# A change to a kernel

A Trainium2 kernel in Tile. Each change is traced through the code before it is run; then its result is given, and at the end why.

## The reference

~~~python
import numpy as np
import jax
import jax.numpy as jnp
def _softmax(x, axis=-1):
    return jax.nn.softmax(x, axis=axis)
def _gelu(x):
    return jax.nn.gelu(x, approximate=True)
def _silu(x):
    return jax.nn.silu(x)
def _sigmoid(x):
    return jax.nn.sigmoid(x)
def _layernorm(x, axis=-1, eps=1e-05):
    m = jnp.mean(x, axis=axis, keepdims=True)
    v = jnp.var(x, axis=axis, keepdims=True)
    return (x - m) / jnp.sqrt(v + eps)
def _scatter_add(tgt, idx, src, axis=0):
    return tgt.at[idx].add(src)
def _segment_sum(src, seg, n):
    return jax.ops.segment_sum(src, seg, n)
kernel_name = 'mk_sandwich_d1_jaxref_r4_2d3a0d'
def setup_inputs(seed: int=0):
    np.random.seed(seed)
    _w = jnp.asarray
    def _L0_attn_setup():
        import jax, jax.numpy as jnp
        import numpy as np
        D_MODEL = 512
        NHEAD = 16
        HEAD_DIM = D_MODEL // NHEAD
        B, L = (4, 1024)
        LN_EPS = 1e-05
        def _decay_lambda(beta):
            tiny = jnp.finfo(jnp.float32).tiny
            return jnp.clip(1.0 - jnp.power(2.0, -beta), tiny, 1.0 - 1e-09)
        def _retention_scan(v, lam):
            v_t = jnp.moveaxis(v, 1, 0)
            lam_b = lam[None, :, None]
            def step(state, vt):
                state = lam_b * state + vt
                return (state, state)
            init = jnp.zeros_like(v_t[0])
            _, out = jax.lax.scan(step, init, v_t)
            return jnp.moveaxis(out, 0, 1)
        def _layernorm(y, gamma, beta):
            mu = jnp.mean(y, axis=-1, keepdims=True)
            var = jnp.mean(jnp.square(y - mu), axis=-1, keepdims=True)
            return (y - mu) * jax.lax.rsqrt(var + LN_EPS) * gamma + beta
        key = jax.random.key(seed)
        ks = jax.random.split(key, 8)
        s = 1.0 / np.sqrt(D_MODEL)
        x = jax.random.normal(ks[0], (B, L, D_MODEL), dtype=jnp.float32)
        Wq = jax.random.uniform(ks[1], (D_MODEL, D_MODEL), jnp.float32, -s, s)
        Wv = jax.random.uniform(ks[2], (D_MODEL, D_MODEL), jnp.float32, -s, s)
        Wo = jax.random.uniform(ks[3], (D_MODEL, D_MODEL), jnp.float32, -s, s)
        Wg = jax.random.uniform(ks[4], (D_MODEL, D_MODEL), jnp.float32, -s, s)
        ln_gamma = jnp.ones((D_MODEL,), jnp.float32)
        ln_beta = jnp.zeros((D_MODEL,), jnp.float32)
        beta = 5.0 + 1.0 * (jnp.arange(NHEAD, dtype=jnp.float32) / float(NHEAD))
        return {'x': x, 'Wq': Wq, 'Wv': Wv, 'Wo': Wo, 'Wg': Wg, 'ln_gamma': ln_gamma, 'ln_beta': ln_beta, 'beta': beta}
    _L0_attn_in = _L0_attn_setup()
    def _L0_ffn_setup():
        import jax, jax.numpy as jnp
        import numpy as np
        B, S, H, I = (1, 64, 512, 1536)
        def _quantized_matmul(x, w, scale):
            wq = w.astype(jnp.float8_e4m3fn).astype(x.dtype)
            y = jnp.einsum('bsi,io->bso', x, wq)
            return y * scale
        key = jax.random.key(seed)
        ks = jax.random.split(key, 7)
        return {'x': jax.random.normal(ks[0], (B, S, H), dtype=jnp.float32), 'gate_w': jax.random.normal(ks[1], (H, I), dtype=jnp.float32) * 0.02, 'up_w': jax.random.normal(ks[2], (H, I), dtype=jnp.float32) * 0.02, 'down_w': jax.random.normal(ks[3], (I, H), dtype=jnp.float32) * 0.02, 'gate_scale': jax.random.uniform(ks[4], (I,), dtype=jnp.float32, minval=0.5, maxval=1.5), 'up_scale': jax.random.uniform(ks[5], (I,), dtype=jnp.float32, minval=0.5, maxval=1.5), 'down_scale': jax.random.uniform(ks[6], (H,), dtype=jnp.float32, minval=0.5, maxval=1.5)}
    _L0_ffn_in = _L0_ffn_setup()
    _d = {'L0_attn_x': _L0_attn_in['x'], 'L0_attn_Wq': _L0_attn_in['Wq'], 'L0_attn_Wv': _L0_attn_in['Wv'], 'L0_attn_Wo': _L0_attn_in['Wo'], 'L0_attn_Wg': _L0_attn_in['Wg'], 'L0_attn_ln_gamma': _L0_attn_in['ln_gamma'], 'L0_attn_ln_beta': _L0_attn_in['ln_beta'], 'L0_attn_beta': _L0_attn_in['beta'], 'L0_ffn_gate_w': _L0_ffn_in['gate_w'], 'L0_ffn_up_w': _L0_ffn_in['up_w'], 'L0_ffn_down_w': _L0_ffn_in['down_w'], 'L0_ffn_gate_scale': _L0_ffn_in['gate_scale'], 'L0_ffn_up_scale': _L0_ffn_in['up_scale'], 'L0_ffn_down_scale': _L0_ffn_in['down_scale']}
    _x0 = _d['L0_attn_x']
    _d['L0_attn_x'] = jax.random.normal(jax.random.fold_in(jax.random.key(seed), 1), (4, 1024, 512), dtype=_x0.dtype)
    del _x0
    return _d
def reference(L0_attn_x, L0_attn_Wq, L0_attn_Wv, L0_attn_Wo, L0_attn_Wg, L0_attn_ln_gamma, L0_attn_ln_beta, L0_attn_beta, L0_ffn_gate_w, L0_ffn_up_w, L0_ffn_down_w, L0_ffn_gate_scale, L0_ffn_up_scale, L0_ffn_down_scale):
    def _L0_attn_ref(x, Wq, Wv, Wo, Wg, ln_gamma, ln_beta, beta):
        import jax, jax.numpy as jnp
        import numpy as np
        D_MODEL = 512
        NHEAD = 16
        HEAD_DIM = D_MODEL // NHEAD
        B, L = (4, 1024)
        LN_EPS = 1e-05
        def _decay_lambda(beta):
            tiny = jnp.finfo(jnp.float32).tiny
            return jnp.clip(1.0 - jnp.power(2.0, -beta), tiny, 1.0 - 1e-09)
        def _retention_scan(v, lam):
            v_t = jnp.moveaxis(v, 1, 0)
            lam_b = lam[None, :, None]
            def step(state, vt):
                state = lam_b * state + vt
                return (state, state)
            init = jnp.zeros_like(v_t[0])
            _, out = jax.lax.scan(step, init, v_t)
            return jnp.moveaxis(out, 0, 1)
        def _layernorm(y, gamma, beta):
            mu = jnp.mean(y, axis=-1, keepdims=True)
            var = jnp.mean(jnp.square(y - mu), axis=-1, keepdims=True)
            return (y - mu) * jax.lax.rsqrt(var + LN_EPS) * gamma + beta
        Bsz, Ls, D = x.shape
        lam = _decay_lambda(beta)
        q = (x @ Wq.T).reshape(Bsz, Ls, NHEAD, HEAD_DIM)
        v = (x @ Wv.T).reshape(Bsz, Ls, NHEAD, HEAD_DIM)
        ret = _retention_scan(v, lam)
        out = (q * ret).reshape(Bsz, Ls, D)
        out = _layernorm(out, ln_gamma, ln_beta)
        g = jax.nn.silu(x @ Wg.T)
        out = out * g
        return out @ Wo.T
    def _L0_ffn_ref(x, gate_w, up_w, down_w, gate_scale, up_scale, down_scale):
        import jax, jax.numpy as jnp
        import numpy as np
        B, S, H, I = (1, 64, 512, 1536)
        def _quantized_matmul(x, w, scale):
            wq = w.astype(jnp.float8_e4m3fn).astype(x.dtype)
            y = jnp.einsum('bsi,io->bso', x, wq)
            return y * scale
        gate = jax.nn.silu(_quantized_matmul(x, gate_w, gate_scale))
        up = _quantized_matmul(x, up_w, up_scale)
        fuse = gate * up
        return _quantized_matmul(fuse, down_w, down_scale)
    x = L0_attn_x
    x = x + _layernorm(_L0_attn_ref(_layernorm(x, axis=-1), L0_attn_Wq, L0_attn_Wv, L0_attn_Wo, L0_attn_Wg, L0_attn_ln_gamma, L0_attn_ln_beta, L0_attn_beta), axis=-1)
    x = x + _layernorm(_L0_ffn_ref(_layernorm(x, axis=-1), L0_ffn_gate_w, L0_ffn_up_w, L0_ffn_down_w, L0_ffn_gate_scale, L0_ffn_up_scale, L0_ffn_down_scale), axis=-1)
    return x
~~~

## The kernel

This version passes the check below.

~~~python
import math
from contextlib import ExitStack
import concourse.bass as bass
import concourse.tile as tile
from concourse import mybir
from concourse.bass import ds, ts
from concourse.masks import make_identity
from concourse._compat import with_exitstack
F32 = mybir.dt.float32
I32 = mybir.dt.int32
F32R = mybir.dt.float32r
F8 = mybir.dt.float8e4
AF = mybir.ActivationFunctionType
ALU = mybir.AluOpType
P = 128
EPS = 1e-5
TINY = 2.0**-126
@with_exitstack
def retention_ffn_sandwich(
    ctx: ExitStack,
    tc: tile.TileContext,
    x: bass.AP,
    wqT: bass.AP,
    wvT: bass.AP,
    woT: bass.AP,
    wgT: bass.AP,
    gamma: bass.AP,
    lnb: bass.AP,
    beta: bass.AP,
    gate_w: bass.AP,
    up_w: bass.AP,
    down_w: bass.AP,
    gate_s: bass.AP,
    up_s: bass.AP,
    down_s: bass.AP,
    out: bass.AP,
    seq: int,
):
    nc = tc.nc
    NT, D = x.shape
    I = gate_w.shape[1]
    NC = D // P
    NI = I // P
    TB = 512
    NS = TB // P
    NB = NT // TB
    const = ctx.enter_context(tc.tile_pool(name="const", bufs=1))
    wpool = ctx.enter_context(tc.tile_pool(name="weights", bufs=1))
    xpool = ctx.enter_context(tc.tile_pool(name="x", bufs=2 * NS))
    big = ctx.enter_context(tc.tile_pool(name="big", bufs=1))
    work = ctx.enter_context(tc.tile_pool(name="work", bufs=2))
    small = ctx.enter_context(tc.tile_pool(name="small", bufs=3))
    dram = ctx.enter_context(tc.tile_pool(name="dram", bufs=2 * NS, space=bass.MemoryType.DRAM))
    ps_a = ctx.enter_context(tc.tile_pool(name="ps_a", bufs=2, space=bass.MemoryType.PSUM))
    ps_f = ctx.enter_context(tc.tile_pool(name="ps_f", bufs=2, space=bass.MemoryType.PSUM))
    ps_d = ctx.enter_context(tc.tile_pool(name="ps_d", bufs=1, space=bass.MemoryType.PSUM))
    class InOrder:
        def __init__(self, engine):
            self.engine = engine
        def __getattr__(self, name):
            op = getattr(self.engine, name)
            return lambda *args, **kwargs: tc.keep_in_program_order(op(*args, **kwargs))
    pe, dve, act, pool, sp = (
        InOrder(e) for e in (nc.tensor, nc.vector, nc.scalar, nc.gpsimd, nc.sync)
    )
    def load_x(t, s, queues):
        xt = xpool.tile([P, D], F32, tag="x", name=f"x_{t}_{s}")
        w = D // len(queues)
        for h, queue in enumerate(queues):
            queue.dma_start(xt[:, ts(h, w)], x[ds(t * TB + s * P, P), ts(h, w)])
        return xt
    x_first = [load_x(0, s, [sp, act]) for s in range(NS)]
    def load_const(src, cols, name):
        t = const.tile([P, cols], F32, tag=name, name=name)
        act.dma_start(t, src)
        return t
    def load_square(src, name):
        w = wpool.tile([P, NC, D], F32, tag=name, name=name)
        v = src.rearrange("(c p) f -> p c f", p=P)
        for h in range(2):
            sp.dma_start(w[:, 2 * h : 2 * h + 2, :], v[:, 2 * h : 2 * h + 2, :])
        return w
    beta_sb = load_const(beta, NC, "beta_sb")
    wv_sb = load_square(wvT, "wv_sb")
    wq_sb = load_square(wqT, "wq_sb")
    gamma_sb = load_const(gamma, NC, "gamma_sb")
    lnb_sb = load_const(lnb, NC, "lnb_sb")
    gs_sb = load_const(gate_s, NI, "gs_sb")
    us_sb = load_const(up_s, NI, "us_sb")
    ds_sb = load_const(down_s.to_broadcast([P, D]), D, "ds_sb")
    gate_sb = wpool.tile([P, NC, I], F32R, tag="gate_sb", name="gate_sb")
    up_sb = wpool.tile([P, NC, I], F32R, tag="up_sb", name="up_sb")
    down_sb = wpool.tile([P, NI, D], F32R, tag="down_sb", name="down_sb")
    gate_v = gate_w.rearrange("(c p) f -> p c f", p=P)
    up_v = up_w.rearrange("(c p) f -> p c f", p=P)
    down_v = down_w.rearrange("(c p) f -> p c f", p=P)
    PW = 2 * NC * P
    pieces = []
    for h in range(NI // 2):
        pieces += [
            (gate_sb[:, :, ts(h, 2 * P)], gate_v[:, :, ts(h, 2 * P)]),
            (up_sb[:, :, ts(h, 2 * P)], up_v[:, :, ts(h, 2 * P)]),
            (down_sb[:, ts(h, 2), :], down_v[:, ts(h, 2), :]),
        ]
    ident = const.tile([P, P], F32, tag="ident", name="ident")
    make_identity(nc, ident)
    mean_w = const.tile([P, P], F32, tag="mean_w", name="mean_w")
    dve.memset(mean_w, 1.0 / D)
    eps_sb = const.tile([P, 1], F32, tag="eps_sb", name="eps_sb")
    dve.memset(eps_sb, EPS)
    neg_low = const.tile([P, 1], F32, tag="neg_low", name="neg_low")
    dve.memset(neg_low, -(2.0**-6))
    low_unit = const.tile([P, 1], F32, tag="low_unit", name="low_unit")
    dve.memset(low_unit, 1.5 * 2.0**14)
    neg_max = const.tile([P, 1], F32, tag="neg_max", name="neg_max")
    dve.memset(neg_max, -448.0)
    nhalf = const.tile([P, NS], F32, tag="nhalf", name="nhalf")
    dve.memset(nhalf, -0.5)
    carry = const.tile([P, NC], F32, tag="carry", name="carry")
    NF = 2 * NI
    over = const.tile([P, NF], F32, tag="over", name="over")
    lam = const.tile([P, NC], F32, tag="lam", name="lam")
    def decay():
        act.activation(lam, beta_sb, AF.Exp, scale=-math.log(2.0))
        dve.tensor_scalar(lam, lam, -1.0, 1.0, ALU.mult, ALU.add)
        dve.tensor_scalar(lam, lam, TINY, 1.0, ALU.max, ALU.min)
    def scratch(n):
        t = big.tile([P, 4, PW], F32, tag="x1n", name=f"scr_{n}", bufs=2)
        return [(t[:, 2 * j, :], t[:, 2 * j + 1, :]) for j in range(2)]
    s0, s1 = scratch(0), scratch(1)
    NFIRST = 8
    places = [(s0, s1)[n % 2][n // 2 % 2] for n in range(NFIRST)]
    places += [s1[n % 2] for n in range(len(pieces) - NFIRST)]
    freed_by = [
        max((m for m in range(n) if places[m] is places[n]), default=None)
        for n in range(len(pieces))
    ]
    def as_dst(z, n):
        return z.rearrange("p (a b) -> p a b", a=pieces[n][0].shape[1])
    def load_piece(n):
        sp.dma_start(as_dst(places[n][0], n), pieces[n][1])
    def round_weights():
        def unit(n):
            w, c = places[n]
            dve.tensor_scalar(c.bitcast(I32), w.bitcast(I32), 0x7F800000, None, ALU.bitwise_and)
            act.activation(c, c, AF.Relu, bias=neg_low)
            act.activation(c, c, AF.Identity, scale=1.5 * 2.0**20, bias=low_unit)
        def finish(n):
            w, c = places[n]
            dve.tensor_tensor(w, w, c, ALU.add)
            yield
            dve.tensor_tensor(pieces[n][0], as_dst(w, n), as_dst(c, n), ALU.subtract)
            for m in range(n + 1, len(pieces)):
                if freed_by[m] == n:
                    load_piece(m)
            yield
        unit(0)
        yield
        for n in range(len(pieces)):
            early = n + 1 < NFIRST
            if not early:
                yield from finish(n)
            if n + 1 < len(pieces):
                unit(n + 1)
                yield
            if early:
                yield from finish(n)
    rounding = round_weights()
    def rounds(n):
        for _ in range(n):
            next(rounding, None)
    def find_over():
        k = 0
        for j in range(4):
            for w in (gate_sb, up_sb, down_sb):
                v = w[:, ts(j, NI // 4), :] if w is down_sb else w[:, :, ts(j, I // 4)]
                for sign in (1.0, -1.0):
                    seen = work.tile(list(v.shape), F8, tag="tok", name=f"seen_{k}", bufs=4)
                    act.activation(
                        seen, v.bitcast(F32), AF.Relu, bias=neg_max, scale=sign,
                        accum_out=over[:, k : k + 1], saturate=False,
                    )
                    k += 1
                    yield
    search = find_over()
    def pass_over():
        total = small.tile([P, 1], F32, tag="total", name="total", bufs=1)
        dve.reduce_sum(total, over, mybir.AxisListType.X)
        po = ps_tile("over_all")
        pe.matmul(po[:, :1], mean_w, total, start=True, stop=True)
        dve.tensor_scalar(total, po[:, :1], 3e38, 3e38, ALU.mult, ALU.mult)
        dve.tensor_scalar(total, total, 0.0, None, ALU.mult)
        dve.tensor_scalar(ds_sb, ds_sb, total, None, ALU.add)
    def stats(src, mv):
        st = small.tile([P, 6], F32, tag="st", name="st")
        dve.bn_stats(st, src)
        dve.bn_aggr(mv, st)
    def rstd_in_place(var, n):
        pool.tensor_scalar(var, var, EPS, 1.0, ALU.add, ALU.mult)
        pool.tensor_tensor(var, var, nhalf[:, :n], ALU.pow)
    def moments(src):
        mv = small.tile([P, 2], F32, tag="mv", name="mv")
        stats(src, mv)
        rstd_in_place(mv[:, 1:2], 1)
        return mv
    def center_scale(dst, src, mv):
        dve.tensor_scalar(dst, src, mv[:, 0:1], mv[:, 1:2], ALU.subtract, ALU.mult)
    def project(po, w, col, parts):
        for c in range(NC):
            for h, part in enumerate(parts):
                pe.matmul(
                    po, w[:, c, ts(col, P)], part[:, c, :],
                    start=(c == 0 and h == 0), stop=(c == NC - 1 and h == len(parts) - 1),
                )
    def ps_tile(name):
        return ps_a.tile([P, TB], F32, tag="pa", name=name)
    def turn(src, name):
        pt = ps_a.tile([P, NC, P], F32, tag="pa", name=name)
        for c in range(NC):
            pe.transpose(pt[:, c, :], src[:, ts(c, P)], ident)
        return pt
    class Retention:
        def __init__(self, t, xt=None):
            self.t = t
            self.xt = xt or [load_x(t, s, [sp]) for s in range(NS)]
            self.mv = small.tile([P, NS, 2], F32, tag="mv4", name=f"mv4_{t}", bufs=2)
            self.pv, self.pq, self.ret, self.g = {}, {}, {}, {}
            self.po, self.mvo, self.x1n, self.kept = {}, {}, {}, {}
        def stats(self, s):
            stats(self.xt[s], self.mv[:, s, :])
        def rstd(self, s=None):
            if s is None:
                rstd_in_place(self.mv[:, :, 1], NS)
            else:
                rstd_in_place(self.mv[:, s, 1:2], 1)
        def new_xnT(self):
            self.xnT = big.tile([P, NC, TB], F32, tag="xnT", name=f"xnT_{self.t}")
        def norm_x(self, s):
            tag, bufs = ("tok", 4) if self.t < 2 else ("xn", 2)
            xn = work.tile([P, D], F32, tag=tag, name=f"xn_{self.t}_{s}", bufs=bufs)
            center_scale(xn, self.xt[s], self.mv[:, s, :])
            self.x1n[s] = xn
        def turn_x(self, s):
            act.copy(self.xnT[:, :, ts(s, P)], turn(self.x1n.pop(s), f"ptx_{self.t}_{s}"))
        def v(self, c):
            self.pv[c] = ps_tile(f"pv_{self.t}_{c}")
            project(self.pv[c], wv_sb, c, [self.xnT])
        def scan(self, c):
            home = big if self.t == 1 and c > 1 else work
            tag, bufs = ("fuse", 3) if home is big else ("ret", 2)
            self.ret[c] = ret = home.tile([P, TB], F32, tag=tag, name=f"ret_{self.t}_{c}", bufs=bufs)
            first = (self.t * TB) % seq == 0
            dve.tensor_tensor_scan(
                ret,
                lam[:, c : c + 1].to_broadcast([P, TB]),
                self.pv.pop(c),
                0.0 if first else carry[:, c : c + 1],
                ALU.mult,
                ALU.add,
            )
            dve.tensor_copy(carry[:, c : c + 1], ret[:, TB - 1 : TB])
        def q(self, c):
            self.pq[c] = ps_tile(f"pq_{self.t}_{c}")
            project(self.pq[c], wq_sb, c, [self.xnT])
        def y_of(self, c):
            if c == 0:
                self.y = big.tile([P, NC, TB], F32, tag="y", name=f"y_{self.t}")
                self.sum = work.tile([P, TB], F32, tag="rstd", name=f"ysum_{self.t}", bufs=1)
            y = self.y
            dve.tensor_tensor(y[:, c, :], self.pq.pop(c), self.ret.pop(c), ALU.mult)
            if c == 1:
                pool.tensor_tensor(self.sum, y[:, 0, :], y[:, 1, :], ALU.add)
            elif c > 1:
                pool.tensor_tensor(self.sum, self.sum, y[:, c, :], ALU.add)
        def mean(self):
            self.mu = ps_tile(f"mu_{self.t}")
            pe.matmul(self.mu, mean_w, self.sum, start=True, stop=True)
        def center(self):
            y = self.y
            self.sum = work.tile([P, TB], F32, tag="rstd", name=f"sqsum_{self.t}", bufs=1)
            for c in range(NC):
                dve.tensor_tensor(y[:, c, :], y[:, c, :], self.mu, ALU.subtract)
                if c == 0:
                    act.activation(self.sum, y[:, 0, :], AF.Square)
                else:
                    sq = work.tile([P, TB], F32, tag="ret", name=f"sq_{self.t}_{c}")
                    act.activation(sq, y[:, c, :], AF.Square)
                    pool.tensor_tensor(self.sum, self.sum, sq, ALU.add)
        def var(self):
            var = ps_tile(f"var_{self.t}")
            pe.matmul(var, mean_w, self.sum, start=True, stop=True)
            self.sum = work.tile([P, TB], F32, tag="rstd", name=f"rstd_{self.t}", bufs=1)
            act.activation(self.sum, var, AF.Sqrt, bias=eps_sb)
        def rstd_y(self):
            dve.reciprocal(self.sum, self.sum)
        def g_of(self, c):
            pg = ps_tile(f"pg_{self.t}_{c}")
            project(pg, wg_sb, c, [self.xnT])
            self.g[c] = work.tile([P, TB], F32, tag="sg", name=f"g_{self.t}_{c}", bufs=3)
            act.activation(self.g[c], pg, AF.Silu)
        def z(self, c):
            y = self.y
            dve.scalar_tensor_tensor(
                y[:, c, :], y[:, c, :], gamma_sb[:, c : c + 1], self.sum, ALU.mult, ALU.mult
            )
            dve.scalar_tensor_tensor(
                y[:, c, :], y[:, c, :], lnb_sb[:, c : c + 1], self.g.pop(c), ALU.add, ALU.mult
            )
        def o(self, s):
            self.po[s] = ps_tile(f"po_{self.t}_{s}")
            for c in range(NC):
                pe.matmul(
                    self.po[s], self.y[:, c, ts(s, P)], wo_sb[:, c, :],
                    start=(c == 0), stop=(c == NC - 1),
                )
        def o_moments(self, s):
            self.mvo[s] = moments(self.po[s])
        def x1_of(self, s):
            self.x1n[s] = work.tile([P, D], F32, tag="tok", name=f"x1n_{self.t}_{s}", bufs=4)
            center_scale(self.x1n[s], self.po.pop(s), self.mvo[s])
            pool.tensor_tensor(self.xt[s], self.xt[s], self.x1n[s], ALU.add)
            self.kept[s] = dram.tile([P, D], F32, tag="kept", name=f"kept_{self.t}_{s}")
            sp.dma_start(self.kept[s], self.xt[s])
        def x1_moments(self, s):
            self.mvo[s] = moments(self.xt[s])
        def x1n_of(self, s):
            center_scale(self.x1n[s], self.xt[s], self.mvo.pop(s))
        def turn_x1n(self, s):
            if s == 0:
                self.x1nT = big.tile(
                    [P, 2, NC, TB], F32R, tag="x1n", name=f"x1nT_{self.t}", bufs=2
                )
                self.pt = {}
            self.pt[s] = turn(self.x1n.pop(s), f"pt1_{self.t}_{s}")
            act.copy(self.x1nT[:, 0, :, ts(s, P)], self.pt[s])
        def rest_of(self, s):
            hi, lo = self.x1nT[:, 0, :, ts(s, P)], self.x1nT[:, 1, :, ts(s, P)]
            dve.tensor_tensor(lo, self.pt.pop(s), hi, ALU.subtract)
    class Ffn:
        def __init__(self, a):
            self.t, self.kept = a.t, a.kept
            self.parts = [a.x1nT[:, 0, :, :], a.x1nT[:, 1, :, :]]
            self.f, self.g = {}, {}
        def gate(self, i):
            pg = ps_f.tile([P, TB], F32, tag="pf", name=f"pfg_{self.t}_{i}")
            project(pg, gate_sb, i, self.parts)
            self.g[i] = work.tile([P, TB], F32, tag="sg", name=f"gate_{self.t}_{i}", bufs=3)
            act.activation(self.g[i], pg, AF.Silu, scale=gs_sb[:, i : i + 1])
        def up(self, i):
            self.pu = ps_f.tile([P, TB], F32, tag="pf", name=f"pfu_{self.t}_{i}")
            project(self.pu, up_sb, i, self.parts)
        def fuse(self, i):
            g = self.g[i]
            dve.scalar_tensor_tensor(g, self.pu, us_sb[:, i : i + 1], g, ALU.mult, ALU.mult)
            f = big.tile([P, 2, TB], F32R, tag="fuse", name=f"fuse_{self.t}_{i}", bufs=3)
            act.copy(f[:, 0, :], g)
            self.f[i] = f
        def rest(self, i):
            f = self.f[i]
            dve.tensor_tensor(f[:, 1, :], self.g.pop(i), f[:, 0, :], ALU.subtract)
        def sums(self):
            self.pds = [
                ps_d.tile([P, D], F32, tag=f"pd{s}", name=f"pd_{self.t}_{s}") for s in range(NS)
            ]
        def down(self, i, tokens=None):
            f = self.f[i]
            for s in range(NS) if tokens is None else tokens:
                for h in range(2):
                    pe.matmul(
                        self.pds[s], f[:, h, ts(s, P)], down_sb[:, i, :],
                        start=(i == 0 and h == 0), stop=(i == NI - 1 and h == 1),
                    )
        def fetch(self):
            self.x1 = []
            for s in range(NS):
                x1 = xpool.tile([P, D], F32, tag="x", name=f"x1_{self.t}_{s}")
                sp.dma_start(x1, self.kept[s])
                self.x1.append(x1)
            self.d = [None] * NS
            self.mv = small.tile([P, NS, 2], F32, tag="mv4", name=f"mvd_{self.t}", bufs=2)
        def scale(self, s):
            self.d[s] = work.tile([P, D], F32, tag="tok", name=f"d_{self.t}_{s}", bufs=4)
            dve.tensor_tensor(self.d[s], self.pds[s], ds_sb, ALU.mult)
        def stats(self, s):
            stats(self.d[s], self.mv[:, s, :])
        def rstd(self, s=None):
            if s is None:
                rstd_in_place(self.mv[:, :, 1], NS)
            else:
                rstd_in_place(self.mv[:, s, 1:2], 1)
        def norm(self, s):
            center_scale(self.d[s], self.d[s], self.mv[:, s, :])
        def shift(self, s):
            mean, rstd = self.mv[:, s, 0:1], self.mv[:, s, 1:2]
            pool.tensor_scalar(mean, mean, -1.0, 1.0, ALU.mult, ALU.mult)
            pool.tensor_tensor(mean, mean, rstd, ALU.mult)
            act.activation(self.d[s], self.d[s], AF.Identity, bias=mean, scale=rstd)
        def add(self, s, engine=pool):
            engine.tensor_tensor(self.d[s], self.d[s], self.x1[s], ALU.add)
            sp.dma_start(out[ds(self.t * TB + s * P, P), :], self.d[s])
    def warm(n):
        for _ in range(n):
            pe.matmul(idle, mean_w, mean_w, start=True, stop=True)
    idle = ps_f.tile([P, P], F32, tag="pf", name="idle")
    for n in range(4):
        load_piece(n)
    wg_sb = load_square(wgT, "wg_sb")
    a = Retention(0, x_first)
    a.new_xnT()
    warm(14)
    a.stats(0)
    a.rstd(0)
    for s in range(NS):
        if s + 1 < NS:
            a.stats(s + 1)
            a.rstd(s + 1)
        a.norm_x(s)
        a.turn_x(s)
        warm(2)
    decay()
    b = Retention(1)
    wo_sb = load_square(woT, "wo_sb")
    for c in range(NC):
        a.v(c)
        a.scan(c)
        rounds((1, 2, 2, 2)[c])
        a.q(c)
        a.y_of(c)
        rounds((3, 3, 3, 0)[c])
    a.g_of(0)
    a.mean()
    for s in range(NS):
        b.stats(s)
    b.rstd()
    a.center()
    a.g_of(1)
    a.g_of(2)
    a.var()
    rounds(4)
    for s in range(NS):
        b.norm_x(s)
    rounds(2)
    a.rstd_y()
    a.g_of(3)
    b.new_xnT()
    for s in range(NS):
        b.turn_x(s)
    a.z(0)
    a.z(1)
    b.v(0)
    b.scan(0)
    a.z(2)
    a.z(3)
    b.v(1)
    b.scan(1)
    b.v(2)
    rounds(1)
    b.scan(2)
    a.o(0)
    rounds(2)
    a.o_moments(0)
    rounds(1)
    a.x1_of(0)
    b.v(3)
    b.scan(3)
    a.o(1)
    a.x1_moments(0)
    a.o_moments(1)
    a.x1n_of(0)
    a.x1_of(1)
    rounds(1)
    a.o(2)
    a.x1_moments(1)
    a.turn_x1n(0)
    a.o_moments(2)
    a.x1n_of(1)
    a.x1_of(2)
    a.rest_of(0)
    a.o(3)
    a.x1_moments(2)
    a.turn_x1n(1)
    a.o_moments(3)
    a.x1n_of(2)
    a.x1_of(3)
    a.rest_of(1)
    b.q(0)
    a.x1_moments(3)
    a.turn_x1n(2)
    b.y_of(0)
    a.x1n_of(3)
    a.rest_of(2)
    b.q(1)
    a.turn_x1n(3)
    b.y_of(1)
    a.rest_of(3)
    rounds(2)
    l = None
    for t in range(NB):
        f, n = Ffn(a), None
        for i in range(NI):
            (f if i else l).rest((i - 1) % NI) if i or l else None
            if t == 0:
                rounds(3)
            if l and i == 0:
                l.fetch()
            if l and i == 2:
                for s in range(NS):
                    l.scale(s)
            if l and i == 3:
                l.norm(0)
                l.add(0)
                l.norm(1)
                l.add(1)
            if n and i == 7:
                n.stats(2)
                n.stats(3)
                n.rstd()
                n.new_xnT()
            if b and i == 5:
                b.z(0)
            if b and i >= 9:
                b.rest_of(i - 9)
            if b and i >= 8:
                b.x1_moments(i - 8)
            f.gate(i)
            if 2 <= t * NI + i < NI + 2:
                next(search)
            if b and t == 0 and i < 2:
                b.q(i + 2)
                b.y_of(i + 2)
            if b and t > 0 and i < 3:
                b.v(i + 1)
                b.scan(i + 1)
            if l and i == 2:
                l.stats(0)
                l.stats(1)
            if b and i == 3:
                b.mean()
                b.center()
                b.g_of(0)
            if b and i == 4:
                b.var()
                b.g_of(1)
                b.rstd_y()
            if b and i == 5:
                b.g_of(2)
                b.z(1)
            if b and i == 6:
                b.g_of(3)
                b.z(2)
            if b and 7 <= i <= 10:
                b.o(i - 7)
            if b and i >= 8:
                b.x1n_of(i - 8)
            if b and 7 <= i <= 10:
                b.o_moments(i - 7)
            if n and i == 11:
                n.v(0)
                n.scan(0)
            if b and i >= 8:
                b.turn_x1n(i - 8)
            f.up(i)
            f.fuse(i)
            if 2 <= t * NI + i < NI + 2:
                next(search)
            if l and i == 2:
                l.stats(2)
                l.stats(3)
                l.rstd()
            if l and i == 3:
                l.norm(2)
                l.add(2)
                l.norm(3)
                l.add(3)
            if b and t > 0 and i < 3:
                b.q(i + 1)
                b.y_of(i + 1)
            if b and i == 6:
                b.z(3)
            if n and i == 6:
                n.stats(0)
                n.stats(1)
            if b and 7 <= i <= 10:
                b.x1_of(i - 7)
            if n and 7 <= i <= 10:
                n.norm_x(i - 7)
            if b and i == 11:
                b.rest_of(3)
            if n and i == 11:
                n.q(0)
                n.y_of(0)
            if i >= 2:
                if i == 2:
                    f.sums()
                if b or i < NI - 1:
                    f.down(i - 2)
            elif l:
                l.down(NI - 2 + i)
            if n and 7 <= i <= 10:
                n.turn_x(i - 7)
            if b and i == 5 and t + 2 < NB:
                n = Retention(t + 2)
            if t == 1 and i == 1:
                pass_over()
        l, a, b = f, b, n
    l.fetch()
    l.rest(NI - 1)
    half = NS // 2
    for i in (NI - 3, NI - 2):
        l.down(i, range(half))
    for s in range(half):
        l.down(NI - 1, [s])
    for s in range(half, NS):
        for i in (NI - 3, NI - 2, NI - 1):
            l.down(i, [s])
    for s in range(NS):
        l.scale(s)
        l.stats(s)
        l.rstd(s)
        if s:
            l.shift(s - 1)
            l.add(s - 1)
    l.shift(NS - 1)
    l.add(NS - 1, dve)
def kernel(**inputs):
    import numpy as _np
    import concourse.bacc as _bacc
    from concourse.bass_utils import run_bass_kernel_spmd as _run
    def given(name):
        return _np.asarray(inputs[name])
    def by_partition(a):
        return a.reshape(-1, P).T
    x = given("L0_attn_x")
    B, L, D = x.shape
    beta = given("L0_attn_beta")
    laid = {
        "x": x.reshape(B * L, D),
        "wqT": given("L0_attn_Wq").T,
        "wvT": given("L0_attn_Wv").T,
        "woT": given("L0_attn_Wo").T,
        "wgT": given("L0_attn_Wg").T,
        "gamma": by_partition(given("L0_attn_ln_gamma")),
        "lnb": by_partition(given("L0_attn_ln_beta")),
        "beta": by_partition(_np.repeat(beta, D // beta.shape[0])),
        "gate_w": given("L0_ffn_gate_w"),
        "up_w": given("L0_ffn_up_w"),
        "down_w": given("L0_ffn_down_w"),
        "gate_s": by_partition(given("L0_ffn_gate_scale")),
        "up_s": by_partition(given("L0_ffn_up_scale")),
        "down_s": given("L0_ffn_down_scale").reshape(1, D),
    }
    nc = _bacc.Bacc("TRN2", target_bir_lowering=False, num_devices=1)
    arrays, args = {}, []
    for name, a in laid.items():
        a = _np.ascontiguousarray(a)
        arrays[f"in_{name}"] = a
        args.append(nc.dram_tensor(f"in_{name}", a.shape, mybir.dt.from_np(a.dtype), kind="ExternalInput").ap())
    out = nc.dram_tensor("out_0", (B * L, D), F32, kind="ExternalOutput").ap()
    with tile.TileContext(nc) as tc:
        retention_ffn_sandwich(tc, *args, out, L)
    r = _run(nc, [arrays], core_ids=[0])
    return r.results[0]["out_0"].reshape(B, L, D)
~~~

## The check

Each version is built for the chip and then run in the instruction-level simulator with its race detector on. The run must end, and the outputs must be finite and agree with the reference within bounds. A version can fail by a data race, a semaphore race, a deadlock, NaN or inf, wrong values, a read of memory that it has not written, or a refusal by the build. The simulator fills memory that was never written with NaN and refuses most reads of bytes that still belong to an earlier tile. Tile gives a tile its slot at its first write; tiles of one tag take their slots in the order in which the code first writes them, while other ready work may be reordered; a deadlock over slots is found when the kernel is built.

## Change 1, to the kernel above

~~~diff
--- before.py
+++ after.py
@@ -143,8 +143,7 @@
         def unit(n):
             w, c = places[n]
             dve.tensor_scalar(c.bitcast(I32), w.bitcast(I32), 0x7F800000, None, ALU.bitwise_and)
-            act.activation(c, c, AF.Relu, bias=neg_low)
-            act.activation(c, c, AF.Identity, scale=1.5 * 2.0**20, bias=low_unit)
+            open_units.append(c)
         def finish(n):
             w, c = places[n]
             dve.tensor_tensor(w, w, c, ALU.add)
@@ -165,10 +164,18 @@
                 yield
             if early:
                 yield from finish(n)
+    open_units = []
     rounding = round_weights()
-    def rounds(n):
+    def units():
+        while open_units:
+            c = open_units.pop(0)
+            act.activation(c, c, AF.Relu, bias=neg_low)
+            act.activation(c, c, AF.Identity, scale=1.5 * 2.0**20, bias=low_unit)
+    def rounds(n, now=True):
         for _ in range(n):
             next(rounding, None)
+            if now:
+                units()
     def find_over():
         k = 0
         for j in range(4):
@@ -493,14 +500,14 @@
     a.turn_x1n(3)
     b.y_of(1)
     a.rest_of(3)
-    rounds(2)
+    rounds(1)
     l = None
     for t in range(NB):
         f, n = Ffn(a), None
         for i in range(NI):
             (f if i else l).rest((i - 1) % NI) if i or l else None
             if t == 0:
-                rounds(3)
+                rounds(3, now=False)
             if l and i == 0:
                 l.fetch()
             if l and i == 2:
@@ -523,6 +530,7 @@
             if b and i >= 8:
                 b.x1_moments(i - 8)
             f.gate(i)
+            units()
             if 2 <= t * NI + i < NI + 2:
                 next(search)
             if b and t == 0 and i < 2:
~~~

### Trace

1. The hunks, in order.
- `unit(n)`: the two ScalarE activations on `c` are removed and `c` is appended to `open_units`. The VectorE mask stays. It touches the `c` rows of `scr_0` and `scr_1` (tag `x1n`, `bufs=2`).
- New list `open_units`, new function `units()` holding the same two activations, and `rounds` gains `now`.
- The last `rounds(2)` before the main loop becomes `rounds(1)`.
- In the loop at `t == 0`, `rounds(3)` becomes `rounds(3, now=False)`.
- `units()` is called after `f.gate(i)`.
No tile, tag, shape or PSUM bank is added.

2. Names and operands. `open_units = []` is bound before the first `next(rounding, None)`, which is the first time `unit` runs. The activations keep their operands: fp32 SBUF `c`, with biases `neg_low` and `low_unit` as [128, 1] SBUF tiles written by `dve.memset` earlier in the code. These are legal for ScalarE.

3. The generator's steps. `NI = 12` gives 18 pieces, and `NFIRST = 8`. Write U(n) for `unit(n)`, A(n) for `dve.tensor_tensor(w, w, c, ALU.add)` and S(n) for the subtract into `pieces[n][0]`.
- Step 1 is U0.
- For n = 0..6 (early): U(n+1) at 2+3n, A(n) at 3+3n, S(n) at 4+3n. So U7 is step 20, A6 is 21, S6 is 22.
- For n = 7..17: A(n) at 23+3(n−7), S(n) at 24+3(n−7), U(n+1) at 25+3(n−7). So A7 = 23, S7 = 24, U8 = 25, A8 = 26, S8 = 27, U9 = 28, A9 = 29, S9 = 30, U10 = 31, up to A17 = 53, S17 = 54.

4. Steps taken before the loop. The `c` loop takes 1+2+2+2 = 7 and 3+3+3+0 = 9, which is 16. Then 4, 2, 1, 2, 1, 1 bring the count to 20, 22, 23, 25, 26, 27. The old `rounds(2)` ended at 29 (A9). The new `rounds(1)` ends at 28 (U9). All these calls have `now=True`, so `units()` runs straight after each `next`. The mask is the last instruction before the yield, so the emitted order is mask, Relu, Identity, exactly as before. The list is empty on entering the loop, with piece 9's `c` complete.

5. Can A(n) be written ahead of its deferred activations? If so, it would add the bare exponent mask and the rounding would be wrong. The loop by hand, at `t == 0`:
- i = 0: steps 29, 30, 31 = A9, S9, U10. `units()` after `f.gate(0)` completes `c` of piece 10.
- i = 1: steps 32, 33, 34 = A10, S10, U11. Then `units()` for piece 11.
- i = 4: steps 41, 42, 43 = A13, S13, U14.
- i = 7: steps 50, 51, 52 = A16, S16, U17. Then `units()` for piece 17.
- i = 8: steps 53, 54 = A17, S17. The third `next` ends the generator and returns the default.
- i = 9..11 and all later `t`: nothing is left and `units()` finds an empty list.
Each trip ends on a U, and the A that reads that `c` opens the next trip, after the unconditional `units()`. With the old count of 29, trip 0 would have been S9, U10, A10 with A10 ahead of the activations. The change to `rounds(1)` is the line that prevents this.

6. Are the rounded weights written before they are read? S(9+k) now falls at the top of trip k. In the old code trip 0 began at step 30 = S9 and trip 8 at 54 = S17, so the trips agree. `gate(i)` reads piece 3·(i//2): `gate(6)` needs piece 9 (trip 0) and `gate(10)` needs piece 15 (trip 6). `up(10)` needs piece 16 (trip 7). `down(8)` at i = 10 needs piece 14 (trip 5), and `down(10)` at t = 1 needs piece 17 (trip 8). Pieces 0 to 8 are finished by step 27. Every matmul reads finished columns.

7. The readers in `find_over`, two per trip from i = 2. Trip 8 reads gate columns 768..1151, pieces 9 and 12 (trips 0 and 3). Trip 9 reads pieces 10 and 13. Trip 10 reads down rows 6..8, pieces 11 and 14. Trip 11 reads gate columns 1152..1535, pieces 12 and 15. At t = 1, trips 0 and 1 read pieces 13, 16 and 14, 17. None precedes its S.

8. Reuse of the scratch halves. Pieces 8, 10, ... use `s1[0]` and 9, 11, ... use `s1[1]`, so `freed_by[m]` is m−2 for m ≥ 10. `load_piece(10)` follows S8 (step 27) and U10 reads that `w` at step 31. `load_piece(11)` follows S9 (step 30) and U11 is step 34. The mask U10 overwrites the `c` that S8 last read, three steps later in code. Between U10 and its activations stands only `f.gate(0)`, which never names `scr_1`. `load_piece(11)` writes `t[:, 2, :]` while the open `c` is `t[:, 1, :]`. Each of these pairs is on a pool tile, in a valid code order, and Tile derives the semaphores from that order.

9. Slots of tag `x1n`. `x1nT_0` takes the slot of `scr_0`, whose last access is S6 at step 22, before `a.turn_x1n(0)`. `x1nT_1` is first written by `act.copy` in `b.turn_x1n(0)` at i = 8 and needs `scr_1` released. The last ScalarE access to `scr_1` is `units()` in trip 7 and the last VectorE access is S17 at the top of trip 8. Both stand ahead of that copy in code, so the release does not wait on anything behind it.

10. Neighbours on ScalarE, for a cycle under `keep_in_program_order`. The Relu and Identity now follow the Silu of `gate(i)` and precede the `seen` activation. That Silu waits for its matmuls and for an `sg` slot (`bufs=3`). The slot is freed by `rest(i−1)`, `b.z` or earlier readers, as in the old order, and no reader of `sg` was moved. A(10+i) on VectorE waits for the Identity of trip i, which waits only on the mask and the Silu of the same trip, both earlier in code. Every new edge points backwards in program order, so no cycle forms. The Trainium skill, in ScalarE: Activation LUTs, states that cheap functions such as relu and identity are in every table set, so the place next to Silu raises no table problem. The removed lines carried no hand-written waits.

11. Weighing. The arithmetic per piece is unchanged: mask, Relu, Identity, add, subtract, in that order for all 18 pieces. No space is added and no slot is released later than before. The riskiest new access is A(n) reading `c` after a deferred unit. It is closed by `rounds(1)`, which aligns each trip to end on a U, together with `units()` after `f.gate(i)`. The version is expected to pass.

Verdict before the run: it passes the check (chance of passing: 95 in 100).

### Result

The version passed the check. It also gave the right result on a Trainium2 chip.

## Why change 1 passed

A near version produced NaN or inf:

~~~text
NonfiniteError: total_1463 has 128 nonfinite elements, 100%
~~~

From that version to this one:

~~~diff
--- before.py
+++ after.py
@@ -501,5 +501,5 @@
     b.y_of(1)
     a.rest_of(3)
-    rounds(2)
+    rounds(1)
     l = None
     for t in range(NB):
~~~

The rule comes from the code: `dve.tensor_tensor(w, w, c, ALU.add)` for a piece must be written after both activations on that piece's `c`. With `now=False` they run only in the `units()` after `f.gate(i)`, so each trip's three steps must end on a `unit`. `rounds(1)` stops the count at 28, `unit(9)`. Trip 0 then runs add 9, subtract 9, `unit(10)`, and so on to piece 17.

The near version's `rounds(2)` stops at 29. Trip 0 becomes subtract 9, `unit(10)`, add 10, so pieces 10 to 17 add the bare mask, about the weight's own size. `units()` then raises `c` to at least `low_unit`, 1.5·2^14 = 24576, and the next trip subtracts that. Those pieces come out near −24576, or lower where the mask exceeds 2^-6.

`find_over` takes Relu with `scale=sign` −1 and bias −448, so `over` is non-zero. `pass_over` spreads the sum to all partitions through `mean_w` and multiplies by `3e38` twice, which overflows in the [128, 1] tile `total`: the message's 128 elements, 100%. The message names the tile, not the instruction; that multiply is the likely writer. The passing version has the same lines, but its rounded weights stay far below 448, `over` is zero and `total` stays zero.

The trace in hindsight. The forecast was right. Step 5 decided it: the count of 28 leaves every trip ending on a `unit`, and it named `rounds(2)` as the order that puts the add of piece 10 ahead of its activations. Step 8 miscounts: the mask of piece 10 (step 31) comes four steps after the subtract of piece 8 (step 27), not three; the order it relies on holds. The near run confirms that hazard and shows its form, which the trace did not follow: a non-finite `total` in `pass_over`, not merely wrong rounding. The pass settles steps 8 to 10, on scratch reuse, `x1n` slots and ScalarE order. Step 10 rested on the behaviour of `keep_in_program_order`, whose lines are not printed.

To carry over. When part of a generator-driven step is deferred to a later flush call, number the yields and check, trip by trip, that each reader of the deferred result is written after the flush; one step of offset in the count before the loop decides it.
